# A change to a kernel

A Trainium2 kernel in raw Bass. Each change is traced through the code before it is run; then its result is given, and at the end why.

## The inputs

From the reference program:

~~~python
kernel_name = 'mk_conv_preact_d2_conv_nchw256_r2_5adcac'
_drawn_inputs = setup_inputs
def setup_inputs(seed: int=0):
    np.random.seed(seed)
    _w = jnp.asarray
    def _rec_inputs():
        import jax
        import jax.numpy as jnp
        _gk = jax.random.key(seed)
        x = -0.0003929 + 0.9999 * jax.random.normal(jax.random.fold_in(_gk, 1), (16, 128, 32, 32), jnp.float32)
        return x
    x = _rec_inputs()
    def _L0_conv_setup():
        import jax, jax.numpy as jnp
        import numpy as np
        from jax import lax
        BN_EPS = 1e-05
        key = jax.random.key(seed)
        ks = jax.random.split(key, 4)
        B, C1, H, W = (16, 128, 32, 32)
        E, C2, K = (4, 128, 3)
        x = jax.random.normal(ks[0], (B, C1, H, W), dtype=jnp.float32)
        w_route = jax.random.normal(ks[1], (E, C1), dtype=jnp.float32) * 0.02
        b_route = jnp.zeros((E,), dtype=jnp.float32)
        w_experts = jax.random.normal(ks[2], (E, C2, C1, K, K), dtype=jnp.float32) * 0.02
        bn_gamma = jnp.ones((C2,), dtype=jnp.float32)
        bn_beta = jnp.zeros((C2,), dtype=jnp.float32)
        bn_mean = jnp.zeros((C2,), dtype=jnp.float32)
        bn_var = jnp.ones((C2,), dtype=jnp.float32)
        return {'x': x, 'w_route': w_route, 'b_route': b_route, 'w_experts': w_experts, 'bn_gamma': bn_gamma, 'bn_beta': bn_beta, 'bn_mean': bn_mean, 'bn_var': bn_var}
    _L0_conv_all = _L0_conv_setup()
    _L0_conv_in = {k: v for k, v in _L0_conv_all.items() if k in ('w_route', 'b_route', 'w_experts', 'bn_gamma', 'bn_beta', 'bn_mean', 'bn_var')}
    del _L0_conv_all
    def _L1_conv_setup():
        import jax, jax.numpy as jnp
        import numpy as np
        key = jax.random.key(seed)
        kx, kw = jax.random.split(key)
        x = jax.random.normal(kx, (32, 128, 56, 56), dtype=jnp.float32)
        W = jax.random.normal(kw, (128, 128, 3, 3), dtype=jnp.float32)
        return {'x': x, 'W': W}
    _L1_conv_all = _L1_conv_setup()
    _L1_conv_in = {k: v for k, v in _L1_conv_all.items() if k in ('W',)}
    del _L1_conv_all
    return {'x': x, 'L0_conv_w_route': _L0_conv_in['w_route'], 'L0_conv_b_route': _L0_conv_in['b_route'], 'L0_conv_w_experts': _L0_conv_in['w_experts'], 'L0_conv_bn_gamma': _L0_conv_in['bn_gamma'], 'L0_conv_bn_beta': _L0_conv_in['bn_beta'], 'L0_conv_bn_mean': _L0_conv_in['bn_mean'], 'L0_conv_bn_var': _L0_conv_in['bn_var'], 'L1_conv_W': _L1_conv_in['W']}
def setup_inputs(seed=0):
    import zlib
    import numpy as np
    out = dict(_drawn_inputs(seed))
    spreads = {'L0_conv_b_route': (0.0, 0.381),
     'L0_conv_bn_gamma': (1.0, 0.2),
     'L0_conv_bn_beta': (0.0, 0.1),
     'L0_conv_bn_mean': (0.0, 0.1),
     'L0_conv_bn_var': (1.0, 0.2)}
    factors = {'L0_conv_w_route': 52.774}
    for name, (base, spread) in spreads.items():
        noise = np.random.default_rng([zlib.crc32(name.encode()), seed]).standard_normal(out[name].shape)
        drawn = base * np.exp(spread * noise) if base else spread * noise
        out[name] = jnp.asarray(drawn.astype(out[name].dtype))
    for name, factor in factors.items():
        out[name] = (out[name] * factor).astype(out[name].dtype)
    return out
~~~

## The kernel

This version passes the check below. Parts that the changes do not touch are left out, as marked.

~~~python
from contextlib import ExitStack
import numpy as np
import concourse.bass as bass
from concourse import mybir
F32 = mybir.dt.float32
F16 = mybir.dt.float16
I32 = mybir.dt.int32
ALU = mybir.AluOpType
ACT = mybir.ActivationFunctionType
B, C, H, W = 16, 128, 32, 32
E, K = 4, 3
HW = H * W
GSIZE = 4
PH = H + 2
KCO = K * C
BANK = 512
GN_EPS = 1e-5
BN_EPS = 1e-5
ACT_SCALE = 256.0
TILES, TROWS = H // 4, 4
POINTS = 6
M1, M2, P1, P2, P0, PINF = range(POINTS)
INVERSE_SCALE = -1.0 / 6.0
K_ZERO, K_INF = -1.5, -6.0
G0, G2, G1 = 0, 1, 2
KX_ORDER = (1, 0, 2)
DIRECT_PARTS = ((G1, (1,)), (G1, (0, 2)), (G0, (0, 1, 2)), (G2, (0, 1, 2)))
TAP_ORDER = (4, 3, 5, 1, 0, 2, 7, 6, 8)
MID, IN = 0, 1
LAG = 3
CHAINS = B + LAG
LATE = 1
LAST_TILES = 6
LAST_ROWS = LAST_TILES * TROWS
LAST_REST = H - LAST_ROWS + 1
LAST_SCALE = 64.0
RING = 3
QUARTERS = 4
WARM = (40, 8, 15, 16, 7)
FIRST_MIX = tuple((p, x) for p in range(4) for x in (1, 2, 3))
P_GAMMA, P_BETA, P_MEAN, P_VAR, P_WROUTE, P_BROUTE, P_COLS = 0, 1, 2, 3, 4, 8, 12
def build(nc, x, w_experts, w_sign, params, out):
# ... lines 43 to 47 left out
    with ExitStack() as ctx:
        def sb(name, shape, dt=F32):
            return ctx.enter_context(nc.sbuf_tensor(name, shape, dt))
        def psum(name, shape):
            return ctx.enter_context(nc.psum_tensor(name, shape, F32))
        def sem(name):
            return ctx.enter_context(nc.semaphore(name))
        X = sb("X", [C, B * HW])
        we = sb("we", [C, E, K, KCO])
        U = [sb(f"U{p}", [C, K, KCO]) for p in range(RING)]
        UM = [sb(f"UM{p}", [C, 4, KCO]) for p in range(2)]
# ... lines 59 to 62 left out
        V = [sb(f"V{p}", [C, TILES, POINTS, W]) for p in range(2)]
# ... lines 64 to 70 left out
        hi = [sb(f"hi{p}", [C, HW if p != (B - 1) % 2 else last_size], F16) for p in range(2)]
        lo = [sb(f"lo{p}", [C, HW if p != (B - 1) % 2 else last_size], F16) for p in range(2)]
        ev = [sb(f"ev{p}", [C, HW]) for p in range(2)]
        ws_raw = sb("ws_raw", [C, K * KCO])
        ws = sb("ws", [C, K * KCO], F16)
        wpoint = sb("wpoint", [C, 4, KCO], F16)
# ... lines 77 to 123 left out
        pb = psum("pb", [C, TILES, 2, W])
        pa = psum("pa", [C, TILES, 2, W])
        pe_ = psum("pe_", [C, TILES, 2, W])
        pc = psum("pc", [C, 2, BANK])
        pd = psum("pd", [C, 2, BANK])
# ... lines 129 to 186 left out
        y_ready = sem("y_ready")
        silu_ready = sem("silu_ready")
# ... lines 189 to 196 left out
        last_hi_ready = sem("last_hi_ready")
        last_lo_ready = sem("last_lo_ready")
        last_m_ready = sem("last_m_ready")
# ... lines 200 to 214 left out
        out_ready = sem("out_ready")
        stored = sem("stored")
        ND = 1
        DVE_RESIDUAL = (0, B - 1)
        def img(i):
            return X[:, i * HW:(i + 1) * HW]
        def quarter(q):
            n = HW // QUARTERS
            return img(0)[:, q * n:(q + 1) * n]
        def flat(ap):
            return ap.rearrange("p a b -> p (a b)")
        def flat3(ap):
            return ap.rearrange("p t k w -> p (t k w)")
        def wait(eng, s, n):
            if n > 0:
                eng.wait_ge(s, n)
        def rank(t):
            return max(t - ND, 0)
        def mixes_before(t):
            return len(DIRECT_PARTS) * (E - 1) * min(t, ND) + (E - 1) * rank(t)
        def firsts_before(t):
            return len(DIRECT_PARTS) * min(t, ND) + rank(t)
        def kernel_part(u, part):
            g, taps = DIRECT_PARTS[part]
            row = u[:, g, :].rearrange("p (k n) -> p k n", k=K)
            return row[:, taps[0]:taps[-1] + 1:max(taps[-1] - taps[0], 2) if len(taps) == 2 else 1, :]
        def direct_bank(i):
            return (pc, pd)[i + 2 - ND]
        def cols(c):
            return (IN if c < LAG else MID), (2 if c < B else 1)
        def small_bank(c):
            return pc[:, c - 1, :] if c in (1, 2) else ps[:]
        def in_one(c):
            return LAG <= c < CHAINS - 1
        def nm(c, k):
            return stats[:, c, k:k + 1]
        def spread(c, k):
            return stats[:, c, 3 - k:4 - k]
        def gstats(c, a, b, step=1):
            return small_bank(c)[:, 256 + 4 * c + a:256 + 4 * c + b:step]
        def gnm(c, k):
            return gstats(c, k, k + 1)
        def gvar(c, k):
            return gstats(c, 3 - k, 4 - k)
        def gnm_chain(c):
            return c + 1 if c < LAG else LAG + 1
        def logits(c):
            return flat3(pa[:])[:, 0:E] if c == 0 else small_bank(c)[:, 128 + E * c:128 + E * (c + 1)]
        def dma_added_before(i):
            return sum(1 for j in range(i % 2, i, 2) if j not in DVE_RESIDUAL)
        def h_before(i):
            return sum(1 for j in DVE_RESIDUAL if j < i)
        def wait_h(eng, i):
            if i == B - 1:
                eng.wait_ge(h_ready, h_before(i) + 2)
            elif i in DVE_RESIDUAL:
                eng.wait_ge(h_ready, h_before(i) + 1)
            else:
                eng.wait_ge(added[i % 2], 16 * (dma_added_before(i) + 1))
        def silus(i):
            return i + 1 + (i == B - 1)
        def his(i):
            return i + 2
        def plane(part, i):
            return part[i % 2][:, 0:HW].rearrange("p (h w) -> p h w", w=W)
        def last_points(part):
            n = LAST_TILES * POINTS * W
            return part[(B - 1) % 2][:, 0:n].rearrange("p (t k w) -> p t k w", k=POINTS, w=W)
        def last_rest(part):
            n = LAST_TILES * POINTS * W
            return part[(B - 1) % 2][:, n:n + LAST_REST * W].rearrange("p (h w) -> p h w", w=W)
        def columns_to(c):
            return sum(cols(k)[1] - cols(k)[0] for k in range(1, c + 1))
        def mixed_to(part, x):
            return FIRST_MIX.index((part, x)) + 1
        def reach(k, first, last, size):
            return max(first, 1 - k), min(last, size + 1 - k)
        block = ctx.enter_context(nc.Block())
        @block.sync
        def _(sp):
            def load(i):
                sp.dma_start(img(i), x_v[i, :, :]).then_inc(x_loaded[i], 16)
            def load_row(slot, row):
                sp.dma_start(we[:, :, slot, :], we_v[:, row, :, :]).then_inc(we_loaded[slot], 16)
            for q in (0, 2):
                sp.dma_start(quarter(q), x_quarters[0, q, :, :]).then_inc(x_quarter_loaded[q], 16)
            sp.dma_start(prm[:], params).then_inc(prm_loaded, 16)
            load(1)
            load_row(G1, 1)
            load_row(G0, 0)
            load_row(G2, 2)
            load(2)
            load(3)
            sp.dma_start(ws_raw[:], ws_v).then_inc(ws_loaded, 16)
            for i in range(4, B):
                sp.wait_ge(x_loaded[i - 3], 16)
                load(i)
            for i in range(B - LATE):
                wait_h(sp, i)
                sp.dma_start(out_v[i, :, :], img(i)).then_inc(h_stored[i], 16)
            sp.wait_ge(out_ready, 2)
            sp.dma_start(out_v[B - 1, :, 0:LAST_ROWS * W], img(B - 1)[:, 0:LAST_ROWS * W]).then_inc(stored, 16)
# ... lines 317 to 321 left out
        def _(pool):
            g = nc.gpsimd
            def power(c):
                a, b = cols(c)
                if c == 0:
                    pool.wait_ge(first_ve_ready, 1)
                else:
                    pool.wait_ge(ve_ready, c)
                g.tensor_tensor(rstd[:, c, a:b], ve[:, c, a:b], nhalf[:, a:b], ALU.pow).then_inc(rstd_ready, 1)
            def residual(i):
                pool.wait_ge(silu_ready, silus(i))
                g.dma_start(img(i), flat3(y[i % 2][:]), accum_op=ALU.add).then_inc(added[i % 2], 16)
            def add_output(i):
                pool.wait_ge(h_stored[i], 16)
                pool.wait_ge(evacuated, i + 1)
                g.dma_start(out_v[i, :, :], ev[i % 2][:], accum_op=ALU.add).then_inc(out_added[i % 2], 16)
            def add_output_half(i, half):
                part = slice(half * BANK, (half + 1) * BANK)
                pool.wait_ge(h_stored[i], 16)
                pool.wait_ge(evacuated, i + half + 1)
                g.dma_start(out_v[i, :, part], ev[i % 2][:, part], accum_op=ALU.add).then_inc(half_added[half], 16)
# ... lines 343 to 370 left out
        def _(pe):
            mm_ = nc.tensor.matmul
            def warm(products):
                for n in range(products):
                    mm_(pd[:, 0, 0:C], ones16[:], ones16[:], start=True, stop=True)
            def first_group_mean():
                pe.wait_ge(agg_ready, 1)
                mm_(gnm(0, IN), gneg[:], agg[0][:, 0:1], start=True, stop=True).then_inc(gnm_ready, 1)
            def wait_bank(c):
                if c > 2:
                    wait(pe, nbias_mid_ready, c - LAG)
                    pe.wait_ge(nbias_in_ready, min(c, B))
                    pe.wait_ge(dev_ready, min(c, B) - 1)
                    pe.wait_ge(th_ready, min(c, B))
            def group_mean(c):
                k = cols(c)[0]
                if k == IN:
                    pe.wait_ge(nm_in_ready, c + 1)
                else:
                    pe.wait_ge(nm_mid_ready, c - LAG + 1)
                wait_bank(c)
                mm_(gnm(c, k), gmat[:], nm(c, k), start=True, stop=True).then_inc(gnm_ready, 1)
            def group_var(c):
                k = cols(c)[0]
                if c == 0:
                    pe.wait_ge(first_spread_ready, 1)
                else:
                    pe.wait_ge(spread_ready, columns_to(c))
                data = first_spread_col[:] if c == 0 else spread(c, k)
                mm_(gvar(c, k), gmat[:], data, start=True, stop=True).then_inc(gvar_ready, 1)
            def group_stats(c):
                if c < B:
                    pe.wait_ge(nm_in_ready, c + 1)
                pe.wait_ge(nm_mid_ready, c - LAG + 1)
                pe.wait_ge(spread_ready, columns_to(c))
                wait_bank(c)
                step = 1 if c < B else 3
                mm_(gstats(c, 0, 4, step), gmat[:], stats[:, c, 0:4:step], start=True, stop=True).then_inc(gvar_ready, 1)
            def route_logits(i):
                pe.wait_ge(pooled_ready, i + 1)
                mm_(logits(i), ones[:], pooled[:, i, :], start=True, stop=True).then_inc(logits_ready, 1)
            def direct_part(i, part, half, some=slice(None)):
                slot, taps = DIRECT_PARTS[part]
# ... lines 414 to 428 left out
                if last and kx == taps[-1]:
                    mm.then_inc(direct_ready, 1)
            def point(t, bank, j, k, weights):
                for n, kx in enumerate(KX_ORDER):
                    c0, c1 = reach(kx, 0, W, W)
                    mm = mm_(bank[:, :, j, c0:c1], weights[:, kx * C:(kx + 1) * C],
                             V[t % 2][:, :, k, c0 + kx - 1:c1 + kx - 1], start=(n == 0), stop=(n == K - 1))
                return mm
            def minus_points(t):
                r = rank(t)
                pe.wait_ge(v_ready, 5 * r + 2)
                wait(pe, minus_ready, r)
                for j, k in enumerate((M1, M2)):
                    pe.wait_ge(kernel_ready, 4 * r + k + 1)
                    mm = point(t, pb, j, k, UM[t % 2][:, k, :])
                mm.then_inc(m_ready, 1)
            def plus_points(t):
                r = rank(t)
                pe.wait_ge(v_ready, 5 * r + 4)
                wait(pe, sums_ready, 2 * r)
                for j, k in enumerate((P1, P2)):
                    pe.wait_ge(kernel_ready, 4 * r + k + 1)
                    mm = point(t, pa, j, k, UM[t % 2][:, k, :])
                mm.then_inc(m_ready, 1)
            def end_points(t):
                r = rank(t)
                pe.wait_ge(v_ready, 5 * r + 5)
                wait(pe, y_ready, 4 * r)
                for j, (k, slot) in enumerate(((P0, G0), (PINF, G2))):
                    mm = point(t, pe_, j, k, U[t % RING][:, slot, :])
                mm.then_inc(m_ready, 1)
            def product(i, part, tap, first, last):
                ky, kx = tap // K, tap % K
                r0, r1 = reach(ky, first // W, last // W, H)
                c0, c1 = reach(kx, 0, W, W)
                rows = pc[:, first // BANK, 0:last - first].rearrange("p (h w) -> p h w", w=W)
                mm = mm_(rows[:, r0 - first // W:r1 - first // W, c0:c1], ws[:, tap * C:(tap + 1) * C],
                         plane((hi, lo)[part], i)[:, r0 + ky - 1:r1 + ky - 1, c0 + kx - 1:c1 + kx - 1],
                         start=(part == 0 and tap == TAP_ORDER[0]), stop=(part == 1 and tap == TAP_ORDER[-1]))
                if part == 1 and tap == TAP_ORDER[-1]:
                    mm.then_inc(conv_ready, 1)
            def sign_half(i, part, half, taps=TAP_ORDER):
                if part == 0:
                    pe.wait_ge(hi_ready, 1 if i == half == 0 else his(i))
                    if half == 0:
                        wait(pe, evacuated, min(i, B - LATE))
                else:
                    pe.wait_ge(lo_ready, i + 1)
                for tap in taps:
                    product(i, part, tap, half * BANK, (half + 1) * BANK)
            def last_pair(part, n):
                r = rank(B)
                bank, points = ((pb, (M1, M2)), (pa, (P1, P2)), (pe_, (P0, PINF)))[n]
                if part == 0:
                    pe.wait_ge(last_hi_ready, n + 1)
                    if n == 0:
                        pe.wait_ge(sign_points_ready, 4)
                        pe.wait_ge(minus_ready, r)
                    elif n == 1:
                        pe.wait_ge(sums_ready, 2 * r)
                    else:
                        pe.wait_ge(y_ready, 4 * r + 2)
                else:
                    pe.wait_ge(last_lo_ready, n + 1)
                for j, k in enumerate(points):
                    weights = ws[:, (k - P0) * 2 * KCO:((k - P0) * 2 + 1) * KCO] if k >= P0 else wpoint[:, k, :]
                    for m, kx in enumerate(KX_ORDER):
                        c0, c1 = reach(kx, 0, W, W)
                        mm = mm_(bank[:, 0:LAST_TILES, j, c0:c1], weights[:, kx * C:(kx + 1) * C],
                                 last_points((hi, lo)[part])[:, :, k, c0 + kx - 1:c1 + kx - 1],
                                 start=(part == j == m == 0), stop=(part == j == 1 and m == K - 1))
                if part == 1:
                    mm.then_inc(last_m_ready, 1)
            def last_residual():
                pe.wait_ge(silu_ready, 1)
                pe.wait_ge(eye_ready, 1)
                pe.wait_ge(h_ready, h_before(B - 1) + 2)
                mm_(pd[:, 0, 0:(H - LAST_ROWS) * W], eye[:], img(B - 1)[:, LAST_ROWS * W:HW], start=True, stop=False)
            def last_direct(part):
                (pe.wait_ge(last_hi_ready, 4) if part == 0 else pe.wait_ge(last_lo_ready, 4))
                rows = pd[:, 0, 0:(H - LAST_ROWS) * W].rearrange("p (h w) -> p h w", w=W)
                for tap in TAP_ORDER:
                    ky, kx = tap // K, tap % K
                    r0, r1 = reach(ky, LAST_ROWS, H, H)
                    c0, c1 = reach(kx, 0, W, W)
                    first = r0 + ky - 1 - (LAST_ROWS - 1)
                    mm = mm_(rows[:, r0 - LAST_ROWS:r1 - LAST_ROWS, c0:c1], ws[:, tap * C:(tap + 1) * C],
                             last_rest((hi, lo)[part])[:, first:first + r1 - r0, c0 + kx - 1:c1 + kx - 1],
                             start=False, stop=(part == 1 and tap == TAP_ORDER[-1]))
                if part == 1:
                    mm.then_inc(last_m_ready, 1)
            def sign_conv_last():
                i = B - 2
                last_pair(0, 0)
                sign_half(i, 1, 1, TAP_ORDER[4:6])
                last_pair(1, 0)
                last_pair(0, 1)
                last_pair(1, 1)
                sign_half(i, 1, 1, TAP_ORDER[6:])
                last_direct(0)
                last_direct(1)
                last_pair(0, 2)
                last_pair(1, 2)
            pe.wait_ge(zeroed, 2)
            warm(WARM[0])
            pe.wait_ge(zeroed, 3)
            pe.wait_ge(gmat_ready, 2)
            first_group_mean()
            warm(WARM[1])
            group_var(0)
            warm(WARM[2])
            route_logits(0)
            warm(WARM[3])
            group_mean(1)
            warm(WARM[4])
            direct_part(0, 0, 0)
            group_var(1)
            direct_part(0, 0, 1)
            direct_part(0, 1, 0)
            route_logits(1)
            direct_part(0, 1, 1)
            direct_part(0, 2, 0)
            group_mean(2)
            direct_part(0, 2, 1, slice(0, 2))
            group_var(2)
            direct_part(0, 2, 1, slice(2, 3))
            direct_part(0, 3, 0)
            direct_part(0, 3, 1)
            route_logits(2)
            for t in range(1, B + 1):
                c = t + LAG - 1
                if t < B:
                    minus_points(t)
# ... lines 562 to 569 left out
                if t == B:
                    sign_conv_last()
                elif t == B - 1:
                    sign_half(t - 1, 0, 0)
                    sign_half(t - 1, 0, 1, TAP_ORDER[:5])
# ... lines 575 to 589 left out
        def _(act):
            activation = nc.scalar.activation
            def mean_in(i):
                act.wait_ge(x_loaded[i], 16)
                wait(act, nm_in_ready, i)
                activation(junk["mean"][:], img(i), ACT.Identity, scale=-1.0 / HW,
                           accum_out=nm(i, IN)).then_inc(nm_in_ready, 1)
            def var_in(i):
                act.wait_ge(nm_in_ready, i + 1)
                wait(act, var_in_ready, i)
                activation(junk["var"][:], img(i), ACT.Square, bias=nm(i, IN),
                           accum_out=var[:, i, IN:IN + 1]).then_inc(var_in_ready, 1)
            def mean_mid(i):
                c = i + LAG
                act.wait_ge(silu_ready, silus(i))
                activation(nm(c, MID), ysum[:, i:i + 1], ACT.Identity, bias=nm(i, IN),
                           scale=-1.0 / HW).then_inc(nm_mid_ready, 1)
            def var_mid(i):
                c = i + LAG
                wait_h(act, i)
                act.wait_ge(nm_mid_ready, i + 1)
                wait(act, var_mid_ready, i)
                activation(junk["mid"][:], img(i), ACT.Square, bias=nm(c, MID),
                           accum_out=var[:, c, MID:MID + 1]).then_inc(var_mid_ready, 1)
            def last_mean():
                i, c = B - 1, CHAINS - 1
                act.wait_ge(silu_ready, silus(i) - 1)
                activation(last_nm[:], ysum[:, i:i + 1], ACT.Identity, bias=nm(i, IN),
                           scale=-1.0 / HW).then_inc(last_nm_ready, 1)
                act.wait_ge(silu_ready, silus(i))
                act.wait_ge(last_nm_ready, 1)
                activation(nm(c, MID), last_ysum[:], ACT.Identity, bias=last_nm[:, 0:1],
                           scale=-1.0 / HW).then_inc(nm_mid_ready, 1)
# ... lines 623 to 656 left out
            def add_variance(c, k):
                act.wait_ge(dev2_ready, c)
                if k == IN:
                    act.wait_ge(var_in_ready, c + 1)
                else:
                    act.wait_ge(var_mid_ready, c - LAG + 1)
                activation(spread(c, k), dev2[:, c, k:k + 1], ACT.Identity, bias=var[:, c, k:k + 1],
                           scale=float(HW)).then_inc(spread_ready, 1)
            def deviation(c):
                if c < B:
                    act.wait_ge(nm_in_ready, c + 1)
                    activation(dev[:, c:c + 1], gnm(c, IN), ACT.Identity, bias=nm(c, IN), scale=-1.0) \
                        .then_inc(dev_ready, 1)
            def deviations(c):
                squares(c)
                deviation(c)
                add_variance(c, IN)
            def variance(c):
                k = cols(c)[0]
                last = c == CHAINS - 1
                act.wait_ge(gvar_ready, c + 1)
                activation(ve[:, c, k:k + 1], gvar(c, k), ACT.Identity, bias=epsilon[:, last:last + 1],
                           scale=1.0 / (HW * (LAST_SCALE if last else ACT_SCALE) ** 2)).then_inc(ve_ready, 1)
# ... lines 680 to 691 left out
            def bias(c, k):
                act.wait_ge(rstd_ready, c + 1)
                activation(nbias[:, c, k:k + 1], gnm(c, k), ACT.Copy,
                           scale=rstd[:, c, k:k + 1]).then_inc((nbias_mid_ready, nbias_in_ready)[k], 1)
            def pooled_plane(i):
                act.wait_ge(dev_ready, i)
                act.wait_ge(rstd_ready, i + 1)
                activation(zr[:, i:i + 1], dev[:, i:i + 1], ACT.Copy, scale=rstd[:, i, IN:IN + 1]) \
                    .then_inc(zr_ready, 1)
            def normalise(i):
                if i - RING >= ND:
                    act.wait_ge(v_ready, 5 * (rank(i - RING) + 1))
                elif i - RING >= 0:
                    act.wait_ge(direct_ready, 2 * (i - RING + 1))
                normalise_rows(i, 0, H)
            def normalise_rows(i, first, last):
                act.wait_ge(nbias_in_ready, i + 1)
                activation(xn[i % RING][:, 1 + first:1 + last, :],
                           img(i).rearrange("p (h w) -> p h w", h=H)[:, first:last, :], ACT.Identity,
                           bias=nbias[:, i, IN:IN + 1], scale=rstd[:, i, IN:IN + 1]).then_inc(xn_ready, 1)
            def routing(i):
                act.wait_ge(logits_ready, i + 1)
                activation(th[:, i, :], logits(i), ACT.Tanh, scale=0.5).then_inc(th_ready, 1)
                act.wait_ge(th_ready, i + 1)
                activation(route[:, i, :], th[:, i, :], ACT.Copy, bias=0.5, scale=0.5).then_inc(route_ready, 1)
            def mix(i):
                act.wait_ge(route_ready, i + 1)
                if i - RING >= ND:
                    act.wait_ge(m_ready, 3 * (rank(i - RING) + 1))
                elif i - RING >= 0:
                    act.wait_ge(direct_ready, 2 * (i - RING + 1))
# ... lines 723 to 726 left out
            def mix_first_part(i, part):
                act.wait_ge(route_ready, i + 1)
                act.wait_ge(we_loaded[DIRECT_PARTS[part][0]], 16)
                activation(kernel_part(U[i % RING], part), kernel_part(we[:, 0, :, :], part), ACT.Copy,
                           scale=route[:, i, 0:1]).then_inc(mix_first, 1)
            def sign_weights():
                act.wait_ge(ws_loaded, 16)
                activation(ws[:], ws_raw[:], ACT.Sign).then_inc(ws_ready, 1)
            def copy_minus(t):
                r = rank(t)
                act.wait_ge(m_ready, 3 * r + 1)
                wait(act, sums_ready, 2 * r)
                activation(minus[:], flat3(pb[:]), ACT.Copy).then_inc(minus_ready, 1)
            def silu(i):
                if i == 0:
                    act.wait_ge(bn_ready, 5)
                if i < ND:
                    act.wait_ge(direct_ready, 2 * (i + 1))
                    activation(flat3(y[i % 2][:]), flat(direct_bank(i)[:]), ACT.Silu, bias=bn_shift[:, 0:1],
                               scale=bn_direct[:, 0:1], accum_out=ysum[:, i:i + 1]).then_inc(silu_ready, 1)
                elif i < B - 1:
                    act.wait_ge(y_ready, 4 * (rank(i) + 1))
                    activation(flat3(y[i % 2][:]), flat3(y[i % 2][:]), ACT.Silu, bias=bn_shift[:, 0:1],
                               scale=bn_tiles[:, 0:1], accum_out=ysum[:, i:i + 1]).then_inc(silu_ready, 1)
                else:
                    for half in range(2):
                        act.wait_ge(y_ready, 4 * rank(i) + 4 + 2 * half)
                        part = flat3(y[i % 2][:, half * (TILES // 2):(half + 1) * (TILES // 2), :, :])
                        activation(part, part, ACT.Silu, bias=bn_shift[:, 0:1], scale=bn_tiles[:, 0:1],
                                   accum_out=(ysum[:, i:i + 1], last_ysum[:])[half]).then_inc(silu_ready, 1)
            def split_hi(i):
                c = i + LAG
                act.wait_ge(nbias_mid_ready, i + 1)
                if i >= 2:
                    act.wait_ge(conv_ready, 2 * (i - 1))
                for first, last in ((0, H // 2 + 1), (H // 2 + 1, H)) if i == 0 else ((0, H),):
                    activation(plane(hi, i)[:, first:last, :], img(i).rearrange("p (h w) -> p h w", h=H)[:, first:last, :],
                               ACT.Identity, bias=nbias[:, c, MID:MID + 1], scale=rstd[:, c, MID:MID + 1]) \
                        .then_inc(hi_ready, 1)
            def split_hn(i):
                c = i + LAG
                wait(act, lo_ready, i)
                activation(hn[:], img(i), ACT.Identity, bias=nbias[:, c, MID:MID + 1],
                           scale=rstd[:, c, MID:MID + 1]).then_inc(hn_ready, 1)
            def last_hi():
# ... lines 772 to 774 left out
                for n, k in enumerate((M1, P1, P0)):
                    act.wait_ge(last_v_ready, (2, 4, 5)[n])
                    activation(last_points(hi)[:, :, k:k + 2, :], V[0][:, 0:LAST_TILES, k:k + 2, :], ACT.Copy,
                               scale=rstd[:, c, MID:MID + 1]).then_inc(last_hi_ready, 1)
                activation(last_rest(hi), xn[1][:, LAST_ROWS:H + 1, :], ACT.Copy,
                           scale=rstd[:, c, MID:MID + 1]).then_inc(last_hi_ready, 1)
            def last_copy_minus():
                act.wait_ge(last_m_ready, 1)
                act.wait_ge(sums_ready, 2 * rank(B))
                activation(minus[:, 0:LAST_TILES * 2 * W], flat3(pb[:])[:, 0:LAST_TILES * 2 * W],
                           ACT.Copy).then_inc(last_minus_ready, 1)
            def last_direct_out():
                act.wait_ge(last_m_ready, 3)
                activation(last_out, pd[:, 0, 0:(H - LAST_ROWS) * W], ACT.Copy,
                           scale=1.0 / LAST_SCALE).then_inc(last_out_ready, 1)
                act.wait_ge(last_out_ready, 1)
                act.dma_start(out_v[B - 1, :, LAST_ROWS * W:HW], last_out).then_inc(stored, 16)
            def evacuate(i):
                act.wait_ge(conv_ready, 2 * (i + 1))
                if i >= 2:
                    act.wait_ge(out_added[i % 2], 16 * (i // 2))
                activation(ev[i % 2][:], flat(pc[:]), ACT.Copy, scale=1.0 / ACT_SCALE).then_inc(evacuated, 1)
            def evacuate_half(i, half):
                act.wait_ge(conv_ready, 2 * i + half + 1)
                act.wait_ge(out_added[i % 2], 16 * (i // 2))
                activation(ev[i % 2][:, half * BANK:(half + 1) * BANK], pc[:, half, :], ACT.Copy,
                           scale=1.0 / ACT_SCALE).then_inc(evacuated, 1)
# ... lines 802 to 884 left out
        def _(dve):
            v = nc.vector
            def group_matrix():
                dve.wait_ge(gdist_ready, 1)
                v.tensor_scalar(gge[:], gdist[:], -float(GSIZE - 1), 1.0 / GSIZE, ALU.is_ge, ALU.mult) \
                 .then_inc(gge_ready, 1)
                dve.wait_ge(gge_ready, 1)
                v.scalar_tensor_tensor(out=gmat[:], in0=gdist[:], scalar=0.0, in1=gge[:], op0=ALU.is_le,
                                       op1=ALU.mult).then_inc(gmat_ready, 1)
                dve.wait_ge(gmat_ready, 1)
                v.tensor_scalar(gneg[:], gmat[:], -1.0, None, ALU.mult).then_inc(gmat_ready, 1)
            def parameters():
                dve.wait_ge(prm_loaded, 16)
                v.tensor_scalar(bn_ve[:], prm[:, P_VAR:P_VAR + 1], BN_EPS, None, ALU.add).then_inc(bn_ve_ready, 1)
                v.tensor_scalar(bshare[:], prm[:, P_BROUTE:P_BROUTE + E], 1.0 / C, None, ALU.mult) \
                 .then_inc(route_prm_ready, 1)
                v.tensor_scalar(wroute[:], prm[:, P_WROUTE:P_WROUTE + E], -1.0 / ACT_SCALE, None, ALU.mult) \
                 .then_inc(route_prm_ready, 1)
            def bn_factor():
                dve.wait_ge(bn_rs_ready, 1)
                v.tensor_tensor(bn_full[:], bn_rs[:], prm[:, P_GAMMA:P_GAMMA + 1], ALU.mult).then_inc(bn_ready, 1)
            def bn_scales():
                dve.wait_ge(bn_ready, 1)
                v.tensor_tensor(bn_mscale[:], bn_full[:], prm[:, P_MEAN:P_MEAN + 1], ALU.mult).then_inc(bn_ready, 1)
                v.tensor_scalar(bn_direct[:], bn_full[:], 1.0 / ACT_SCALE, None, ALU.mult).then_inc(bn_ready, 1)
                v.tensor_scalar(bn_tiles[:], bn_full[:], INVERSE_SCALE / ACT_SCALE, None, ALU.mult) \
                 .then_inc(bn_ready, 1)
            def bn_offset():
                dve.wait_ge(bn_ready, 2)
                v.tensor_tensor(bn_shift[:], prm[:, P_BETA:P_BETA + 1], bn_mscale[:], ALU.subtract) \
                 .then_inc(bn_ready, 1)
            def part_stats(i, n):
                size = HW // parts[i].shape[1]
                v.bn_stats(parts[i][:, n, :], img(i)[:, n * size:(n + 1) * size]).then_inc(parts_ready, 1)
            def aggregate(i):
                dve.wait_ge(parts_ready, QUARTERS + 2 * i)
                v.bn_aggr(agg[i][:], parts[i][:]).then_inc(agg_ready, 1)
            def columns(i):
                dve.wait_ge(agg_ready, i + 1)
                v.tensor_scalar(nm(i, IN), agg[i][:, 0:1], -1.0, None, ALU.mult).then_inc(nm_in_ready, 1)
                v.tensor_scalar(var[:, i, IN:IN + 1], agg[i][:, 1:2], float(HW), None, ALU.mult) \
                 .then_inc(var_in_ready, 1)
            def first_spread():
                dve.wait_ge(gnm_ready, 1)
                v.tensor_scalar(first_d[:], gnm(0, IN), agg[0][:, 0:1], None, ALU.add) \
                 .then_inc(first_d_ready, 1)
                dve.wait_ge(first_d_ready, 1)
                v.scalar_tensor_tensor(out=first_spread_col[:], in0=first_d[:], scalar=first_d[:, 0:1],
                                       in1=agg[0][:, 1:2], op0=ALU.mult, op1=ALU.add).then_inc(first_spread_ready, 1)
            def first_routes():
                dve.wait_ge(route_prm_ready, 2)
                v.tensor_scalar(first_dev[:], wroute[:], first_d[:, 0:1], -1.0, ALU.mult, ALU.mult) \
                 .then_inc(first_dev_ready, 1)
                v.tensor_scalar(base[:], agg[0][:, 0:1], first_d[:, 0:1], None, ALU.subtract).then_inc(base_ready, 1)
            def first_variance():
                dve.wait_ge(gvar_ready, 1)
                v.tensor_scalar(ve[:, 0, IN:IN + 1], gvar(0, IN), 1.0 / ACT_SCALE ** 2,
                                GN_EPS / ACT_SCALE ** 2, ALU.mult, ALU.add).then_inc(first_ve_ready, 1)
            def first_pooled():
                dve.wait_ge(first_dev_ready, 1)
                dve.wait_ge(rstd_ready, 1)
                v.scalar_tensor_tensor(out=pooled[:, 0, :], in0=first_dev[:], scalar=rstd[:, 0, IN:IN + 1],
                                       in1=bshare[:], op0=ALU.mult, op1=ALU.add).then_inc(pooled_ready, 1)
            def top_rows():
                dve.wait_ge(nbias_in_ready, 1)
                dve.wait_ge(zeroed, 4 + RING)
                last = H // 2 + 1
                v.tensor_scalar(xn[0][:, 1:1 + last, :], img(0).rearrange("p (h w) -> p h w", h=H)[:, 0:last, :],
                                rstd[:, 0, IN:IN + 1], nbias[:, 0, IN:IN + 1], ALU.mult, ALU.add) \
                 .then_inc(xn_top_ready, 1)
            def pool_routes(c):
                if c < B:
                    dve.wait_ge(zr_ready, c)
                    v.scalar_tensor_tensor(out=pooled[:, c, :], in0=wroute[:], scalar=zr[:, c:c + 1], in1=bshare[:],
                                           op0=ALU.mult, op1=ALU.add).then_inc(pooled_ready, 1)
            def mix_part(part, e):
                if e == 1:
                    dve.wait_ge(mix_first, part + 1)
                else:
                    dve.wait_ge(mixed, mixed_to(part, e - 1))
                u = kernel_part(U[0], part)
                v.scalar_tensor_tensor(out=u, in0=kernel_part(we[:, e, :, :], part), scalar=route[:, 0, e:e + 1],
                                       in1=u, op0=ALU.mult, op1=ALU.add).then_inc(mixed, 1)
            def mix(i, e):
                if i < ND or i >= B:
                    return
                if e == 1:
                    dve.wait_ge(mix_first, firsts_before(i) + 1)
                else:
                    dve.wait_ge(mixed, mixes_before(i) + e - 1)
                v.scalar_tensor_tensor(out=flat(U[i % RING][:]), in0=flat(we[:, e, :, :]), scalar=route[:, i, e:e + 1],
                                       in1=flat(U[i % RING][:]), op0=ALU.mult, op1=ALU.add).then_inc(mixed, 1)
            def even_rows(i):
                if i < ND or i >= B:
                    return
                u = U[i % RING]
                dve.wait_ge(mixed, mixes_before(i + 1))
                v.tensor_tensor(even[:, 0, :], u[:, G0, :], u[:, G2, :], ALU.add).then_inc(even_ready, 1)
                v.scalar_tensor_tensor(out=even[:, 1, :], in0=u[:, G2, :], scalar=4.0, in1=u[:, G0, :],
                                       op0=ALU.mult, op1=ALU.add).then_inc(even_ready, 1)
# ... lines 985 to 995 left out
            def all_rows(i):
                if i < ND or i >= B:
                    return
                dve.wait_ge(xn_ready, i + 1)
                v.scalar_tensor_tensor(out=flat3(e_rows[:]), in0=flat(xn[i % RING][:, 0:H, :]), scalar=-4.0,
                                       in1=flat(xn[i % RING][:, 2:2 + H, :]), op0=ALU.mult, op1=ALU.add) \
                 .then_inc(e_ready, 1)
            def inner_rows(i):
                if i < ND or i >= B:
                    return
                rows = lambda first: xn[i % RING][:, first:first + H, :].rearrange("p (t k) w -> p t (k w)", k=TROWS)
                v.tensor_tensor(f_rows[:].rearrange("p t k w -> p t (k w)"), rows(2)[:, :, W:3 * W],
                                rows(0)[:, :, W:3 * W], ALU.subtract).then_inc(f_ready, 1)
# ... lines 1009 to 1018 left out
            def transform_plus(i):
                if i < ND or i >= B:
                    return
                vi = V[i % 2]
                v.tensor_tensor(vi[:, :, P1, :], e_rows[:, :, 2, :], e_rows[:, :, 1, :], ALU.add) \
                 .then_inc(v_ready, 1)
                v.scalar_tensor_tensor(out=vi[:, :, P2, :], in0=f_rows[:, :, 0, :], scalar=2.0,
                                       in1=f_rows[:, :, 1, :], op0=ALU.mult, op1=ALU.add).then_inc(v_ready, 1)
            def transform_ends(i):
                if i < ND or i >= B:
                    return
                vi = V[i % 2]
                er = e_rows[:].rearrange("p t k w -> p t (k w)")
                v.tensor_tensor(vi[:].rearrange("p t k w -> p t (k w)")[:, :, P0 * W:(PINF + 1) * W],
                                er[:, :, 2 * W:4 * W], er[:, :, 0:2 * W], ALU.subtract).then_inc(v_ready, 1)
            def inverse_sums(t):
                r = rank(t)
                dve.wait_ge(minus_ready, r + 1)
                dve.wait_ge(m_ready, 3 * r + 2)
                v.tensor_tensor(flat3(sums[:]), flat3(pa[:]), minus[:], ALU.add).then_inc(sums_ready, 1)
                v.tensor_tensor(flat3(diffs[:]), flat3(pa[:]), minus[:], ALU.subtract).then_inc(sums_ready, 1)
            def inverse_inner(t):
                r, yt = rank(t), y[t % 2]
# ... lines 1042 to 1052 left out
                v.scalar_tensor_tensor(out=yt[:, :, 1, :], in0=diffs[:, :, 1, :], scalar=-0.5, in1=diffs[:, :, 0, :],
                                       op0=ALU.mult, op1=ALU.add).then_inc(y_ready, 1)
                v.tensor_tensor(yt[:, :, 2, :], sums[:, :, 0, :], sums[:, :, 1, :], ALU.subtract).then_inc(y_ready, 1)
            def inverse_outer(t):
                r, yt = rank(t), y[t % 2]
                dve.wait_ge(outer_ready, 2 * r + 2)
                dve.wait_ge(m_ready, 3 * r + 3)
                for a, b in ((0, TILES // 2), (TILES // 2, TILES)) if t == B - 1 else ((0, TILES),):
                    for k, row, scale in ((0, 0, K_ZERO), (1, 3, K_INF)):
                        v.scalar_tensor_tensor(out=yt[:, a:b, row, :], in0=pe_[:, a:b, k, :], scalar=scale,
                                               in1=outer[:, a:b, k, :], op0=ALU.mult, op1=ALU.add) \
                         .then_inc(y_ready, 1)
            def residual(i):
                dve.wait_ge(silu_ready, silus(i))
                v.tensor_tensor(img(i), flat3(y[i % 2][:]), img(i), ALU.add).then_inc(h_ready, 1)
            def residual_last():
                i = B - 1
                for half in range(2):
                    dve.wait_ge(silu_ready, silus(i) - 1 + half)
                    part = img(i)[:, half * BANK:(half + 1) * BANK]
                    rows = flat3(y[i % 2][:, half * (TILES // 2):(half + 1) * (TILES // 2), :, :])
                    v.tensor_tensor(part, rows, part, ALU.add).then_inc(h_ready, 1)
            def low_part(i):
                dve.wait_ge(hn_ready, i + 1)
                dve.wait_ge(hi_ready, his(i))
                if i >= 2:
                    dve.wait_ge(conv_ready, 2 * (i - 1))
                v.tensor_tensor(lo[i % 2][:, 0:HW], hn[:], hi[i % 2][:, 0:HW], ALU.subtract).then_inc(lo_ready, 1)
            def sign_points():
                dve.wait_ge(ws_ready, 1)
# ... lines 1083 to 1089 left out
                for k, op, scale in ((M1, ALU.subtract, -2.0), (P1, ALU.add, 2.0)):
                    v.tensor_tensor(wpoint[:, k, :], even_s[:, 0, :], g(1), op).then_inc(sign_points_ready, 1)
                    v.scalar_tensor_tensor(out=wpoint[:, k + 1, :], in0=g(1), scalar=scale, in1=even_s[:, 1, :],
                                           op0=ALU.mult, op1=ALU.add).then_inc(sign_points_ready, 1)
# ... lines 1094 to 1096 left out
            def centre_last():
                i, c = B - 1, CHAINS - 1
                dve.wait_ge(gnm_ready, gnm_chain(c))
                v.tensor_scalar(last_gm[:], gnm(c, MID), 1.0, None, ALU.mult).then_inc(last_gm_ready, 1)
                dve.wait_ge(last_gm_ready, 1)
                dve.wait_ge(h_ready, h_before(i) + 2)
                v.tensor_scalar(xn[1][:, 1:1 + H, :], img(i).rearrange("p (h w) -> p h w", h=H), last_gm[:, 0:1], None,
                                ALU.add).then_inc(centred, 1)
            def last_rows_of_points():
                dve.wait_ge(centred, 1)
                n = LAST_ROWS
                v.scalar_tensor_tensor(out=flat3(e_rows[:, 0:LAST_TILES]), in0=flat(xn[1][:, 0:n, :]), scalar=-4.0,
                                       in1=flat(xn[1][:, 2:2 + n, :]), op0=ALU.mult, op1=ALU.add) \
                 .then_inc(last_e_ready, 1)
                rows = lambda first: xn[1][:, first:first + n, :].rearrange("p (t k) w -> p t (k w)", k=TROWS)
                v.tensor_tensor(f_rows[:, 0:LAST_TILES].rearrange("p t k w -> p t (k w)"), rows(2)[:, :, W:3 * W],
                                rows(0)[:, :, W:3 * W], ALU.subtract).then_inc(last_f_ready, 1)
            def last_transform_pairs():
                er, fr, vi = e_rows[:, 0:LAST_TILES], f_rows[:, 0:LAST_TILES], V[0][:, 0:LAST_TILES]
                dve.wait_ge(last_e_ready, 1)
                dve.wait_ge(last_f_ready, 1)
                for k, op, scale in ((M1, ALU.subtract, -2.0), (P1, ALU.add, 2.0)):
                    v.tensor_tensor(vi[:, :, k, :], er[:, :, 2, :], er[:, :, 1, :], op).then_inc(last_v_ready, 1)
                    v.scalar_tensor_tensor(out=vi[:, :, k + 1, :], in0=fr[:, :, 0, :], scalar=scale,
                                           in1=fr[:, :, 1, :], op0=ALU.mult, op1=ALU.add).then_inc(last_v_ready, 1)
            def last_transform_ends():
                er, vi = e_rows[:, 0:LAST_TILES], V[0][:, 0:LAST_TILES]
                ew = er.rearrange("p t k w -> p t (k w)")
                v.tensor_tensor(vi.rearrange("p t k w -> p t (k w)")[:, :, P0 * W:(PINF + 1) * W],
                                ew[:, :, 2 * W:4 * W], ew[:, :, 0:2 * W], ALU.subtract).then_inc(last_v_ready, 1)
            def last_low_pair(n):
                c, k = CHAINS - 1, (M1, P1, P0)[n]
                dve.wait_ge(rstd_ready, c + 1)
                dve.wait_ge(sign_points_ready, 4)
                dve.wait_ge(last_hi_ready, n + 1)
                dve.wait_ge(last_v_ready, (2, 4, 5)[n])
                v.scalar_tensor_tensor(out=last_points(lo)[:, :, k:k + 2, :], in0=V[0][:, 0:LAST_TILES, k:k + 2, :],
                                       scalar=rstd[:, c, MID:MID + 1], in1=last_points(hi)[:, :, k:k + 2, :],
                                       op0=ALU.mult, op1=ALU.subtract).then_inc(last_lo_ready, 1)
            def last_low_rest():
                c = CHAINS - 1
                dve.wait_ge(last_hi_ready, 4)
                v.scalar_tensor_tensor(out=last_rest(lo), in0=xn[1][:, LAST_ROWS:H + 1, :],
                                       scalar=rstd[:, c, MID:MID + 1], in1=last_rest(hi), op0=ALU.mult,
                                       op1=ALU.subtract).then_inc(last_lo_ready, 1)
            def last_inverse():
                n, scale = LAST_TILES * 2 * W, INVERSE_SCALE / LAST_SCALE
                dve.wait_ge(last_minus_ready, 1)
                dve.wait_ge(last_m_ready, 2)
                v.tensor_tensor(flat3(sums[:])[:, 0:n], flat3(pa[:])[:, 0:n], minus[:, 0:n], ALU.add) \
                 .then_inc(last_sums_ready, 1)
                v.tensor_tensor(flat3(diffs[:])[:, 0:n], flat3(pa[:])[:, 0:n], minus[:, 0:n], ALU.subtract) \
                 .then_inc(last_sums_ready, 1)
                sm, df, yt = sums[:, 0:LAST_TILES], diffs[:, 0:LAST_TILES], y[0][:, 0:LAST_TILES]
                wait_h(dve, B - 2)
                dve.wait_ge(last_sums_ready, 1)
                v.tensor_tensor(yt[:, :, 2, :], sm[:, :, 0, :], sm[:, :, 1, :], ALU.subtract) \
                 .then_inc(last_rows_ready, 1)
                v.scalar_tensor_tensor(out=yt[:, :, 0, :], in0=sm[:, :, 1, :], scalar=-0.25, in1=sm[:, :, 0, :],
                                       op0=ALU.mult, op1=ALU.add).then_inc(last_rows_ready, 1)
                dve.wait_ge(last_sums_ready, 2)
                v.scalar_tensor_tensor(out=yt[:, :, 1, :], in0=df[:, :, 1, :], scalar=-0.5, in1=df[:, :, 0, :],
                                       op0=ALU.mult, op1=ALU.add).then_inc(last_rows_ready, 1)
                v.scalar_tensor_tensor(out=yt[:, :, 3, :], in0=df[:, :, 1, :], scalar=-2.0, in1=df[:, :, 0, :],
                                       op0=ALU.mult, op1=ALU.add).then_inc(last_rows_ready, 1)
                dve.wait_ge(last_rows_ready, 4)
                part = img(B - 1)[:, 0:LAST_ROWS * W]
                v.scalar_tensor_tensor(out=part, in0=flat3(yt), scalar=scale, in1=part, op0=ALU.mult, op1=ALU.add) \
                 .then_inc(inner_added, 1)
            def last_outputs():
                dve.wait_ge(inner_added, 1)
                dve.wait_ge(last_m_ready, 4)
                rows = img(B - 1).rearrange("p (t k w) -> p t k w", k=TROWS, w=W)
                for k, row, scale in ((0, 0, K_ZERO), (1, 3, K_INF)):
                    part = rows[:, 0:LAST_TILES, row, :]
                    v.scalar_tensor_tensor(out=part, in0=pe_[:, 0:LAST_TILES, k, :],
                                           scalar=scale * INVERSE_SCALE / LAST_SCALE, in1=part,
                                           op0=ALU.mult, op1=ALU.add).then_inc(out_ready, 1)
            group_matrix()
            for q in range(QUARTERS):
                dve.wait_ge(x_quarter_loaded[q], 16)
                part_stats(0, q)
            aggregate(0)
            parameters()
            columns(0)
            first_spread()
            first_routes()
            first_variance()
            dve.wait_ge(x_loaded[1], 16)
            part_stats(1, 0)
            first_pooled()
            part_stats(1, 1)
            top_rows()
            aggregate(1)
            columns(1)
            for part in range(2):
                for x in (1, 2, 3):
                    mix_part(part, x)
            mix_part(2, 1)
            pool_routes(1)
            mix_part(2, 2)
            mix_part(2, 3)
            bn_factor()
            bn_scales()
            all_rows(1)
            bn_offset()
# ... lines 1203 to 1251 left out
def kernel(x, L0_conv_w_route, L0_conv_b_route, L0_conv_w_experts, L0_conv_bn_gamma, L0_conv_bn_beta,
# ... lines 1253 to 1265 left out
    args = [nc.dram_tensor(n, a.shape, mybir.dt.from_np(a.dtype), kind="ExternalInput").ap() for n, a in arrays.items()]
    out = nc.dram_tensor("out", (B, C, H, W), F32, kind="ExternalOutput").ap()
# ... lines 1268 to 1271 left out
~~~

## The check

Each version is built for the chip and then run in the instruction-level simulator with its race detector on. The run must end, and the outputs must be finite and agree with the reference within bounds. A version can fail by a data race, a semaphore race, a deadlock, NaN or inf, wrong values, a read of memory that it has not written, or a refusal by the build. The simulator fills memory that was never written with NaN and refuses most reads of bytes that still belong to an earlier tile.

## Change 1, to the kernel above

~~~diff
--- before.py
+++ after.py
@@ -478,26 +478,38 @@
                     product(i, part, tap, half * BANK, (half + 1) * BANK)
             def last_pair(part, n):
                 r = rank(B)
-                bank, points = ((pb, (M1, M2)), (pa, (P1, P2)), (pe_, (P0, PINF)))[n]
+                bank, points = ((pb, (M1, M2)), (pa, (P1, P2)))[n]
                 if part == 0:
                     pe.wait_ge(last_hi_ready, n + 1)
                     if n == 0:
                         pe.wait_ge(sign_points_ready, 4)
                         pe.wait_ge(minus_ready, r)
-                    elif n == 1:
+                    else:
                         pe.wait_ge(sums_ready, 2 * r)
-                    else:
-                        pe.wait_ge(y_ready, 4 * r + 2)
                 else:
                     pe.wait_ge(last_lo_ready, n + 1)
                 for j, k in enumerate(points):
-                    weights = ws[:, (k - P0) * 2 * KCO:((k - P0) * 2 + 1) * KCO] if k >= P0 else wpoint[:, k, :]
                     for m, kx in enumerate(KX_ORDER):
                         c0, c1 = reach(kx, 0, W, W)
-                        mm = mm_(bank[:, 0:LAST_TILES, j, c0:c1], weights[:, kx * C:(kx + 1) * C],
+                        mm = mm_(bank[:, 0:LAST_TILES, j, c0:c1], wpoint[:, k, kx * C:(kx + 1) * C],
                                  last_points((hi, lo)[part])[:, :, k, c0 + kx - 1:c1 + kx - 1],
                                  start=(part == j == m == 0), stop=(part == j == 1 and m == K - 1))
                 if part == 1:
+                    mm.then_inc(last_m_ready, 1)
+            def last_ends():
+                r = rank(B)
+                pe.wait_ge(last_hi_ready, 3)
+                pe.wait_ge(y_ready, 4 * r + 2)
+                for j, k in enumerate((P0, PINF)):
+                    weights = ws[:, j * 2 * KCO:(j * 2 + 1) * KCO]
+                    for part in range(2):
+                        if j == 0 and part == 1:
+                            pe.wait_ge(last_lo_ready, 3)
+                        for m, kx in enumerate(KX_ORDER):
+                            c0, c1 = reach(kx, 0, W, W)
+                            mm = mm_(pe_[:, 0:LAST_TILES, j, c0:c1], weights[:, kx * C:(kx + 1) * C],
+                                     last_points((hi, lo)[part])[:, :, k, c0 + kx - 1:c1 + kx - 1],
+                                     start=(part == m == 0), stop=(part == 1 and m == K - 1))
                     mm.then_inc(last_m_ready, 1)
             def last_residual():
                 pe.wait_ge(silu_ready, 1)
@@ -527,8 +539,7 @@
                 sign_half(i, 1, 1, TAP_ORDER[6:])
                 last_direct(0)
                 last_direct(1)
-                last_pair(0, 2)
-                last_pair(1, 2)
+                last_ends()
             pe.wait_ge(zeroed, 2)
             warm(WARM[0])
             pe.wait_ge(zeroed, 3)
@@ -1165,9 +1176,9 @@
                  .then_inc(inner_added, 1)
             def last_outputs():
                 dve.wait_ge(inner_added, 1)
-                dve.wait_ge(last_m_ready, 4)
                 rows = img(B - 1).rearrange("p (t k w) -> p t k w", k=TROWS, w=W)
                 for k, row, scale in ((0, 0, K_ZERO), (1, 3, K_INF)):
+                    dve.wait_ge(last_m_ready, 4 + k)
                     part = rows[:, 0:LAST_TILES, row, :]
                     v.scalar_tensor_tensor(out=part, in0=pe_[:, 0:LAST_TILES, k, :],
                                            scalar=scale * INVERSE_SCALE / LAST_SCALE, in1=part,
~~~

### Trace

1. Hunks in order.
 - `last_pair` loses its third case: bank `pe_`, points P0 and PINF, the `ws` slices and the `y_ready` wait. `pb` and `pa` stay.
 - New `last_ends` writes `pe_` with j outermost and part inside it. It waits on `last_hi_ready` 3, `y_ready` 4r+2 and `last_lo_ready` 3, uses `start=(part == m == 0)` for each j, and increments `last_m_ready` once per j.
 - `sign_conv_last` calls `last_ends()` in place of the two `last_pair(·, 2)` calls.
 - `last_outputs` on the Vector engine replaces one wait for 4 with `last_m_ready` 4 + k inside the loop.

2. `last_pair` for n = 0 and 1. The weights are now `wpoint[:, k, kx * C:(kx + 1) * C]`. For k = 0..3 the old expression took `wpoint[:, k, :]` and then the same column slice, so the operand is identical. For n = 1 the `else` branch waits `sums_ready` 2r, which was the old `elif`. The start flag is true once per bank and the stop flag is unchanged. Nothing differs here.

3. Weights in `last_ends`. The old slice was `(k - P0) * 2 * KCO`. With P0 = 4 and PINF = 5, j equals k - P0, giving columns 0:384 and 768:1152. These are kernel rows 0 and 2 of `ws`, as before. The moving operand is `last_points(hi or lo)[:, :, k, ...]`, the same bytes. `ws` is fp16 and hi/lo are fp16, as before.

4. Waits in `last_ends`: does any operand go unguarded? `last_hi_ready` 3 is the increment for k = P0, whose activation covers `k:k + 2`, so both P0 and PINF of hi are written. `last_low_pair(2)` likewise writes both points of lo and brings `last_lo_ready` to 3. PE waits for that before the first lo product (j = 0, part 1), and program order carries the wait to j = 1. `last_direct(1)` earlier on PE already waited for `last_lo_ready` 4. `y_ready`: r = rank(16) = 15, so the target is 62. Images 1 to 14 give 56. Image 15 gives 4 outer increments (two halves, two rows) plus the two inner ones, making 62. So the earlier reads of `pe_` have finished. This closes.

5. Accumulation bits. `pe_` is [128, 8, 2, 32] fp32, which is 8·2·32·4 = 2048 bytes per partition: exactly one bank holding both j = 0 and j = 1. With j = 0, part 0, m = 0, `start` is true and clears the bank. The kx = 1 product covers all 32 columns, and the next five add. With j = 1, part 0, m = 0, `start` is true again and clears the whole bank's bits. Does that damage j = 0? The Trainium skill on PSUM says only bits are cleared, not data, and that the harm falls on a group still open. The six j = 0 products were already issued and land in issue order, and none follows, so the j = 0 sums survive. The old version opened both columns with one start over clear bits. The new form is numerically equal.

6. Semaphore counts. `last_m_ready` takes +1 from pair 0, +1 from pair 1, +1 from `last_direct(1)`, +1 from j = 0 and +1 from j = 1, so it goes 1, 2, 3, 4, 5. Its waiters are `last_copy_minus` 1, `last_inverse` 2, `last_direct_out` 3, and `last_outputs` 4 and then 5. All increments come from one engine in order, so each value has one meaning. The last target of 5 is reached, so no wait stays unmet. `last_ends` waits on nothing that `last_outputs` produces, so there is no cycle.

7. The first trip of `last_outputs` against the second trip of `last_ends`. Trip k = 0: the Vector engine passes `last_m_ready` ≥ 4, which fires when the last j = 0 product completes. It then reads `pe_[:, 0:LAST_TILES, 0, :]`. Meanwhile PE goes straight on to j = 1 with no wait: `last_lo_ready` is asked only when `j == 0 and part == 1`. It issues six products into `pe_[:, 0:LAST_TILES, 1, c0:c1]`. Is there an order between that read and those writes? The Vector engine's other wait, `inner_added` 1, concerns its own earlier instruction. PE waits on neither `out_ready` nor anything else after the read. So none exists.

8. Do the two accesses conflict? The columns are disjoint (j = 0 against j = 1), so no byte is shared. The bank is the same, and both cover all 128 partitions, so all four quadrants. The Trainium skill's PSUM page says that a TensorE write and a VectorE read on one bank × quadrant at once collide even at disjoint columns. The hardware neither stalls nor arbitrates, it raises an error, and colliding reads mostly return wrong data. Its rule is to guard by bank, not by address.

9. Can they meet in time? Each j = 1 product streams 6·32 = 192 columns or slightly fewer. At 2.4 GHz that is about 80 ns, so six take about 480 ns warm. The read starts shortly after the semaphore if `inner_added` is already up. `last_inverse` needs only `last_m_ready` 2, which precedes the last `sign_half` taps, `last_direct` and j = 0, so it may well be done. Even if it were late, no semaphore makes the order certain.

10. Does the surrounding code respect this per-bank rule? `wait_bank` holds PE until `nbias_mid_ready`, `nbias_in_ready`, `dev_ready` and `th_ready` arrive, although each chain uses its own columns of the small bank. `inverse_outer` waits `m_ready` 3r+3, after both columns of `pe_`. Within `pc`, `evacuate_half` overlaps PE only across the two separate banks. The old `last_outputs` waited until both columns were complete. The split wait is the place that drops this.

11. Second trip: k = 1 waits for 5, after all PE writes, so it is clean. The store waits `out_ready` 2, unchanged.

12. Weighing. Weights, operands, accumulate bits, counts and liveness all close. One fault remains: the VectorE read of `pe_` column 0 after `last_m_ready` 4 and the TensorE writes of `pe_` column 1 share one 2 KiB bank with nothing ordering them. The values would be right if bytes alone mattered, so the forecast is a PSUM bank conflict reported as a data race.

Verdict before the run: it fails with a data race (chance of passing: 8 in 100).

### Result

The version failed with a data race.

~~~text
PsumBankConflict: PSUM bank conflict (core 0): DVE READ(pe_) and the earlier PE WRITE(pe_) both use PSUM bank 2, partitions 0-31, and nothing orders them: the earlier instruction is PE instruction #1008 and engine DVE is only synchronized with PE instructions through #1002.
Prior Instruction I-1654 :  PE Matmult out=[dt.float32@pe__set+32:[[512, 128], [64, 6], [1, 31]]] in=[dt.float16@lo1_set+161:[[1440, 128], [192, 6], [1, 31]], dt.float16@ws_set+1024:[[1152, 128], [1, 128]]] start_tensor_calc=False stop_tensor_calc=True tile_size=(128, 128) tile_position=(0, 0)  update:S[last_m_ready]++1
Current Instruction I-3546 : DVE TensorScalarPtr wait:S[last_m_ready]>=4 out=[dt.float32@X_set+15360:[[16384, 128], [128, 6], [1, 32]]] in=[dt.float32@pe__set:[[512, 128], [64, 6], [1, 32]], 0.00390625, dt.float32@X_set+15360:[[16384, 128], [128, 6], [1, 32]]] op0=AluOpType.mult reverse0=False op1=AluOpType.add reverse1=False apply_transpose=False is_tensor_scalar_addr=False is_scalar_tensor_tensor=True is_tensor_tensor_scan=False negate_second_output=False  update:S[out_ready]++1
~~~

## Trying a fix

Steps 7 and 8 found it: I-3546 is synchronized through PE #1002, while I-1654, PE #1008, writes `pe_+32` in bank 2. The early read needs PINF in another bank. `pb` serves: `last_minus_ready` 1 says its last reader, `last_copy_minus`, has finished.

~~~diff
--- before.py
+++ after.py
@@ -503,4 +503,6 @@
                 for j, k in enumerate((P0, PINF)):
                     weights = ws[:, j * 2 * KCO:(j * 2 + 1) * KCO]
+                    if j == 1:
+                        pe.wait_ge(last_minus_ready, 1)
                     for part in range(2):
                         if j == 0 and part == 1:
@@ -508,5 +510,5 @@
                         for m, kx in enumerate(KX_ORDER):
                             c0, c1 = reach(kx, 0, W, W)
-                            mm = mm_(pe_[:, 0:LAST_TILES, j, c0:c1], weights[:, kx * C:(kx + 1) * C],
+                            mm = mm_((pe_, pb)[j][:, 0:LAST_TILES, j, c0:c1], weights[:, kx * C:(kx + 1) * C],
                                      last_points((hi, lo)[part])[:, :, k, c0 + kx - 1:c1 + kx - 1],
                                      start=(part == m == 0), stop=(part == 1 and m == K - 1))
@@ -1181,5 +1183,5 @@
                     dve.wait_ge(last_m_ready, 4 + k)
                     part = rows[:, 0:LAST_TILES, row, :]
-                    v.scalar_tensor_tensor(out=part, in0=pe_[:, 0:LAST_TILES, k, :],
+                    v.scalar_tensor_tensor(out=part, in0=(pe_, pb)[k][:, 0:LAST_TILES, k, :],
                                            scalar=scale * INVERSE_SCALE / LAST_SCALE, in1=part,
                                            op0=ALU.mult, op1=ALU.add).then_inc(out_ready, 1)
~~~

The read after `last_m_ready` 4 touches `pe_`, and the remaining six products touch only `pb`, whose ScalarE read ended before `last_minus_ready` 1. That increment needs only earlier products, so a cycle is unlikely, though the ScalarE call order is left out. Each group starts with a full-width kx = 1 product in its own bank, and the second output still waits for 5. No allocation is added. Chance of passing: 93 in 100.

The patched version passed the check.

The run confirms that the patched version passes, built and simulated (not run on a chip). The patch cures the fault: column 0 is read from `pe_` while the PINF products write `pb`. It gives up a little freedom, as those products now follow `last_copy_minus`. The forecast's "That increment needs only earlier products" is false: `last_copy_minus` also waits `sums_ready` 2·15 = 30, from the Vector engine. The call order on ScalarE is left out, as the forecast says.

## Why change 1 failed

The deciding rule is stated by the message and by the Trainium skill's PSUM page: two engines must be ordered per bank and quadrant, even at disjoint columns. Before the change, the single wait for `last_m_ready` 4 stood after the products of both columns, so the first output could not read while the second column was being written.

A chip could be harmed (not run). That page says an actual overlap raises a collision error, and that colliding reads mostly return wrong data.

The trace in hindsight. The forecast was right, and steps 7 and 8 decided it. The recounts hold: `y_ready` 62, `last_m_ready` up to 5, 2048 bytes. Step 9 is false in "`last_inverse` needs only `last_m_ready` 2". It also waits `last_minus_ready` 1 and `wait_h(dve, B - 2)`, which is `added[0]` at 112. The verdict did not rest on that. The result settles that the read is unordered with the writes. Step 9's timing, whether they overlap on a chip, stays open (not run). The inner two `y_ready` increments of step 4 lean on `inverse_inner`, partly left out.

To carry over. When one wait for a finished PSUM tile is split so that a reader starts on part of it, check whether TensorE still writes the rest in the same 2 KiB bank and the same 32-partition quadrants. Disjoint columns do not separate them, so the parts need different banks, different quadrants or an order.
